# A change to a kernel

A Trainium2 kernel in raw Bass. Each change is traced through the code before it is run; then its result is given, and at the end why.

## The inputs

From the reference program:

~~~python
kernel_name = 'mk_decoder_postln_d1_seqx_r8_305cf8'
~~~

The reference program's inputs, by name, type and shape:

~~~text
x: float32 [2, 512, 128]
ctx_1024: float32 [2, 154, 128]
L0_attn_Wq: float32 [128, 128]
L0_attn_Wk: float32 [128, 128]
L0_attn_Wv: float32 [128, 128]
L0_attn_Wo: float32 [128, 128]
L0_attn_bo: float32 [128]
L0_xattn_Wq: float32 [128, 128]
L0_xattn_bq: float32 [128]
L0_xattn_Wk: float32 [128, 128]
L0_xattn_bk: float32 [128]
L0_xattn_Wv: float32 [128, 128]
L0_xattn_bv: float32 [128]
L0_xattn_Wo: float32 [128, 128]
L0_xattn_bo: float32 [128]
L0_ffn_gate_w: float32 [15, 128]
L0_ffn_fc1_w: float32 [15, 256, 128]
L0_ffn_fc1_b: float32 [15, 256]
L0_ffn_geglu_mult: float32 [15, 128]
L0_ffn_fc2_w: float32 [15, 128, 128]
L0_ffn_fc2_b: float32 [15, 128]
L0_ffn_s_fc1_w: float32 [512, 128]
L0_ffn_s_fc1_b: float32 [512]
L0_ffn_s_geglu_mult: float32 [256]
L0_ffn_s_fc2_w: float32 [128, 256]
L0_ffn_s_fc2_b: float32 [128]
~~~

## The kernel

This version passes the check below. Parts that the changes do not touch are left out, as marked.

~~~python
from contextlib import ExitStack
import concourse.bass as bass
from concourse import mybir
F32 = mybir.dt.float32
F32R = mybir.dt.float32r
BF16 = mybir.dt.bfloat16
ALU = mybir.AluOpType
ACT = mybir.ActivationFunctionType
AX = mybir.AxisListType
P = 128
D = 128
B, N = 2, 512
NT = B * N // P
TPB = N // P
H, DH = 16, 8
NS = 154
C2 = NS - P
QA = N - NS
QB0 = QA - 2 * P
QB = P - QB0
G = 4
E = 15
U = 17
LNEPS = 1e-5
EPS = 1e-6
NEG = -1e10
PAD = -3e38
SCALE = DH ** -0.5
UPL = 4
R = 4
WSPLIT = P
HK = [0,3,6,1,2,3,6,2,3,6]
XA, XB, XC, XD, XE, XF, XG, XH, XI = 5, 8, 1, 14, 0, 5, 8, 9, 1
LAG = 3
assert QB == C2 and QB0 + QB == P and U == 1 + UPL * 4
def build(nc, x, xT, ctxT, wA, boA, wqs, wks, bqs, bks, wv, bv, wo, wop, boX, gateT, w1T, b1, mult,
          w2T, b2, comb_dram, out):
    with ExitStack() as ctx:
        def sb(name, shape, dt=F32):
            return ctx.enter_context(nc.sbuf_tensor(name, shape, dt))
        def sem(name):
            return ctx.enter_context(nc.semaphore(name))
        bank = [ctx.enter_context(nc.psum_tensor(f"bank{i}", [P, 512], F32)) for i in range(8)]
        ident = sb("ident", [P, P])
        ident16 = sb("ident16", [P, P], BF16)
        identr = sb("identr", [P, P], F32R)
        headmask = sb("headmask", [P, P])
        selD = sb("selD", [P, P])
        maskf = sb("maskf", [P, 2, P])
        maskS = sb("maskS", [P, P], BF16)
        maskT = sb("maskT", [P, P], BF16)
        lomask = sb("lomask", [P, 2])
        mcol = sb("mcol", [P, 1])
        x_sb = sb("x_sb", [P, NT, D])
        xT_sb = sb("xT_sb", [P, NT * P])
        wA_sb = sb("wA_sb", [P, 4 * D])
        ctx_sb = sb("ctx_sb", [P, B * NS])
        bo_bc = sb("bo_bc", [P, 3, D])
        wqs_sb = sb("wqs_sb", [P, G, P])
        wks_sb = sb("wks_sb", [P, G, P])
        bqk_sb = sb("bqk_sb", [P, 2, G])
        wv_sb = sb("wv_sb", [P, D])
        wo_sb = sb("wo_sb", [P, D])
        wop_sb = sb("wop_sb", [P, G, D])
        gate_sb = sb("gate_sb", [P, 16])
        w1_sb = sb("w1_sb", [P, U, 2 * P])
        b1_sb = sb("b1_sb", [P, U, 2])
        mult_sb = sb("mult_sb", [P, U])
        w2_sb = sb("w2_sb", [P, U, D])
        b2_sb = sb("b2_sb", [16, D])
        ek = sb("ek", [P, 4, 2, P])
        ksb = sb("ksb", [P, NT, P])
        vsb = sb("vsb", [P, NT, P + 1])
        eq = sb("eq", [P, B, N])
        qT = sb("qT", [P, B, N])
        bd = sb("bd", [P, B, P + H])
        rden = sb("rden", [P, 4, 2, H])
        osb = sb("osb", [P, 4, 2, P])
        oT = sb("oT", [P, 2, 4, P])
        xb = sb("xb", [P, NT, D])
        y = sb("y", [P, NT, D])
        st = sb("st", [P, NT, 6])
        mv = sb("mv", [P, NT, 2])
        lnv = sb("lnv", [P, NT])
        rstd = sb("rstd", [P, NT])
        x1 = sb("x1", [P, NT, D])
        x1b = osb[:].rearrange("p i t d -> p (i t) d")
        epsc = sb("epsc", [P, 1])
        vx = sb("vx", [P, B, 2, D])
        va = sb("va", [P, B, 2, H, 32])
        mvT = sb("mvT", [P, B])
        mv_bc = sb("mv_bc", [P, B, P])
        mv_t2 = sb("mv_t2", [P, B, P])
        cb = sb("cb", [P, B, D])
        fullk = sb("fullk", [P, G, B * NS])
        fullq = fullk
        stacks = sb("stacks", [P, 2, G, B * NS], F32R)
        hisk = sb("hisk", [P, G, B * NS], F32R)
        hisq = hisk
        ks = stacks[:, 0, :, :]
        qs = stacks[:, 1, :, :]
        x1T = sb("x1T", [P, B, NS])
        mA = sb("mA", [P, B, H])
        mB = sb("mB", [P, B, H])
        mmA = sb("mmA", [P, G, P])
        mmB = sb("mmB", [P, G, P])
        pT1 = sb("pT1", [P, B, H, NS])
        pT2 = sb("pT2", [P, B, H, C2])
        oraw = sb("oraw", [P, B, G, NS])
        rdx = fullk[:].rearrange("p g (b n) -> p (g b n)", b=B).rearrange("p (b g n) -> p b g n", b=B, g=G)
        on = sb("on", [P, B, G, 2 * P])
        st2 = sb("st2", [P, NT, 6])
        mv2 = sb("mv2", [P, NT, 2])
        lnv2 = sb("lnv2", [P, NT])
        rstd2 = sb("rstd2", [P, NT])
        y2 = x_sb
        x2 = xb
        x2hi = sb("x2hi", [P, B, N], F32R)
        x2lo = sb("x2lo", [P, B, N], F32R)
        ghi = sb("ghi", [P, 16], F32R)
        glo = sb("glo", [P, 16], F32R)
        LG = E + 5
        lg = sb("lg", [P, NT, LG])
# ... lines 124 to 164 left out
        S = {n: sem(n) for n in names}
        slot_filled = [[sem(f"slot_filled{s}{j}") for j in range(UPL)] for s in range(B)]
        block = ctx.enter_context(nc.Block())
        PAIRS = [(2, 3), (6, 7), (0, 1), (4, 5)]
        POS = {t: 2 * i + j for i, pr in enumerate(PAIRS) for j, t in enumerate(pr)}
        NUMBANK = [4, 5, 0, 1]
        KSTBANK = [7, 2, 3, 6]
        WOBANK = [6, 7]
        ORDER2 = [0, 1, 4, 5, 2, 3, 6, 7]
        HALF = [ORDER2[0:4], ORDER2[4:8]]
        X2BANK = [7, 7]
        WOXBANK = [1, 5]
        OUTBANK = [4, 5]
        WALK = [(0, 7, False), (7, 15, True), (15, 22, False), (22, 30, True), (30, 2 * U, False)]
        def walk(engine, item, after={}):
            for n0, n1, loop in WALK:
                if not loop:
                    for n in range(n0, n1):
                        item(n, n // U, n % U, n)
                        for step in after.get(n, ()):
                            step()
                else:
                    with engine.Fori(0, (n1 - n0) // UPL) as i:
                        for j in range(UPL):
                            item(UPL * i + (n0 + j), n0 // U, UPL * i + (n0 + j - U * (n0 // U)), n0 + j)
        def hooks(*steps):
            after = {}
            for n, step in steps:
                after.setdefault(n, []).append(step)
            return after
        def PE_AFTER(wo_x, attended_x2, router, comb_transposes, y_transposes):
            return hooks((HK[0], lambda: wo_x(1)), (HK[1], attended_x2), (HK[2], lambda: router(1)),
                         (15, lambda: comb_transposes(1)), (20, lambda: y_transposes(0)))
        def back(n, s, u, k):
            if isinstance(n, int):
                return n - k, (n - k) // U, (n - k) % U
            return n - k, s, u - k
        def slot(k):
            return k // G, k % G
# ... lines 204 to 243 left out
        def _(pe):
# ... lines 245 to 263 left out
            def kstack(g):
                mm(bank[KSTBANK[g]][:, 0:B * NS], wks_sb[:, g, :], ctx_sb[:], start=True, stop=True).then_inc(S["kst_mm"], 1)
# ... lines 266 to 277 left out
            def num(i):
                b = PAIRS[i][0] // TPB
                pe.wait_ge(S["q_ready"], b + 1)
                pe.wait_ge(S["bdk_ready"], b + 1)
                if i == 2:
                    pe.wait_ge(S["bdk_ready"], B)
                if i < 2:
                    pe.wait_ge(S["q_ready"], i + 1)
                for j, t in enumerate(PAIRS[i]):
                    r = mm(bank[NUMBANK[i]][:, j * 256:j * 256 + P + H], qT[:, b, (t % TPB) * P:(t % TPB + 1) * P],
                           bd[:, b, :], start=True, stop=True)
                r.then_inc(S["num_mm"], 1)
            def o_transposes(i):
                pe.wait_ge(S["o_ready"], i + 1)
                if i == 0:
                    pe.wait_ge(S["c_ident"], 1)
                    pe.wait_ge(S["kst_full"], 2)
                if i == 2:
                    pe.wait_ge(S["kst_full"], 3)
                for j in range(2):
                    c = (i % 2) * 2 + j
                    r = nc.tensor.transpose(bank[2 + i // 2][:, c * P:(c + 1) * P], osb[:, i, j, :], ident[:])
                if i % 2:
                    r.then_inc(S["oT_mm"], 1)
            def wo_a(h):
                pe.wait_ge(S["oT_ready"], h + 1)
                if h == 0:
                    pe.wait_ge(S["kst_full"], 4)
                else:
                    pe.wait_ge(S["cb_ready"], 1)
                for c in range(4):
                    r = mm(bank[WOBANK[h]][:, c * P:(c + 1) * P], oT[:, h, c, :], wA_sb[:, 3 * D:4 * D], start=True, stop=True)
                r.then_inc(S["wo_mm"], 1)
# ... lines 311 to 316 left out
            for b in range(B):
                mm(bank[7][:, b:b + 1], vx[:, b, 0, :], mcol[:], start=True, stop=False)
                i = mm(bank[7][:, b:b + 1], vx[0:C2, b, 1, :], mcol[0:C2, :], start=False, stop=True)
            i.then_inc(S["mean_mm"], 1)
            o_transposes(1)
# ... lines 322 to 348 left out
            def scores(n):
# ... lines 350 to 354 left out
                for j in range(2):
                    v, g = slot(2 * c + j)
                    rows = slice(32 * v, 32 * v + 32)
                    mm(bk[:, j * NS:(j + 1) * NS], qs[rows, g, q0 + QB:q0 + NS], ks[rows, g, q0:q0 + NS],
                       start=(j == 0), stop=False, skip_group_check=True, tile_position=(32 * v, 0))
                for j in range(2):
                    v, g = slot(2 * c + j)
                    rows = slice(32 * v, 32 * v + 32)
                    b0 = 2 * NS + j * C2
                    mm(bk[0:QB, b0:b0 + C2], qs[rows, g, q0:q0 + QB], ks[rows, g, q0:q0 + C2],
                       start=False, stop=False, skip_group_check=True, tile_position=(32 * v, 0))
                mm(bk[0:QB, 2 * NS:2 * NS + 2 * C2].rearrange("p (h n) -> p h n", h=2), ident16[0:QB, 0:QB],
                   maskS[0:QB, 0:C2].unsqueeze(1).broadcast_to([QB, 2, C2]), start=False, stop=False, skip_group_check=True)
                mm(bk[:, 0:2 * NS].rearrange("p (h n) -> p h n", h=2)[:, :, C2:NS], ident16[:],
                   maskS[:].unsqueeze(1).broadcast_to([P, 2, P]), start=False, stop=True, skip_group_check=True)\
                    .then_inc(S["s_mm"], 1)
            def max_transposes(b):
                pe.wait_ge(S["mlo_ready"], 2 * (b + 1))
                if b:
                    pe.wait_ge(S["lg_ready"], 1)
                    pe.wait_ge(S["x2lo_ready"], 1)
                for g in range(G):
                    o = bank[6 + g // 2][:, (g % 2) * NS:(g % 2 + 1) * NS]
                    nc.tensor.transpose(o[:, 0:QB], mmB[0:QB, g, :], ident[0:QB, 0:QB])
                    r = nc.tensor.transpose(o[:, QB:NS], mmA[:, g, :], ident[:])
                r.then_inc(S["mt_mm"], 1)
            def scores_T(n):
# ... lines 382 to 387 left out
                for j in range(2):
                    v, g = slot(2 * c + j)
                    rows = slice(32 * v, 32 * v + 32)
                    mm(bk[:, j * NS:(j + 1) * NS], ks[rows, g, q0:q0 + P], qs[rows, g, q0:q0 + NS],
                       start=(j == 0), stop=False, skip_group_check=True, tile_position=(32 * v, 0))
                for j in range(2):
                    v, g = slot(2 * c + j)
                    rows = slice(32 * v, 32 * v + 32)
                    b0 = 2 * NS + j * C2
                    mm(bk[0:C2, b0:b0 + C2], ks[rows, g, q0 + P:q0 + NS], qs[rows, g, q0 + P:q0 + NS],
                       start=False, stop=False, skip_group_check=True, tile_position=(32 * v, 0))
                mm(bk[0:C2, 2 * NS:2 * NS + 2 * C2].rearrange("p (h n) -> p h n", h=2), ident16[0:C2, 0:C2],
                   maskT[0:C2, 0:C2].unsqueeze(1).broadcast_to([C2, 2, C2]), start=False, stop=False, skip_group_check=True)
                mm(bk[:, 0:2 * NS].rearrange("p (h n) -> p h n", h=2)[:, :, 0:P], ident16[:],
                   maskT[:].unsqueeze(1).broadcast_to([P, 2, P]), start=False, stop=True, skip_group_check=True)\
                    .then_inc(S["sT_mm"], 1)
            def pv(b, u):
                pe.wait_ge(S["p_ready"], 2 * (8 * b + 2 * u + 2))
                pe.wait_ge(S["va_ready"], 1 + 2 * B)
                if b == 1 and u == 0:
                    pe.wait_ge(S["oraw_ready"], 2)
                o = bank[4 + u // 2][:, (u % 2) * NS:(u % 2 + 1) * NS]
                for w in range(G):
                    k = G * u + w
                    mm(o[32 * w:32 * w + 32, :], va[:, b, 0, k, :], pT1[:, b, k, :], start=(u % 2 == 0), stop=False,
                       skip_group_check=True, tile_position=(0, 32 * w))
                for w in range(G):
                    k = G * u + w
                    r = mm(o[32 * w:32 * w + 32, P:NS], va[0:C2, b, 1, k, :], pT2[0:C2, b, k, :], start=False, stop=True,
                           skip_group_check=True, tile_position=(0, 32 * w))
                r.then_inc(S["pv_mm"], 1)
            def den_bc(b):
                pe.wait_ge(S["c_selD"], 1)
                for hf in range(2):
                    pe.wait_ge(S["oraw_ready"], 2 * b + hf + 1)
                    pe.wait_ge(S["cT_ready"], 1)
                    if b:
                        pe.wait_ge(S["rln_ready"], 2)
                    mm(bank[6 + hf][:, 0:2 * NS], selD[:], oraw[:, b, 2 * hf:2 * hf + 2, :].rearrange("p u n -> p (u n)"),
                       start=True, stop=True).then_inc(S["db_mm"], 1)
            def wo_x(b):
                pe.wait_ge(S["on_ready"], 2 * (b + 1))
                pe.wait_ge(S["ld_wop"], 16)
                pe.wait_ge(S["m_ready"], 32)
                if b:
                    pe.wait_ge(S["oraw_ready"], 4)
                for j in range(2):
                    o = bank[WOXBANK[b]][:, j * P:(j + 1) * P]
                    if j == 0:
                        mm(o, mv_t2[:, b, :], wo_sb[:], start=True, stop=False)
                    for u in range(G):
                        r = mm(o, on[:, b, u, j * P:(j + 1) * P], wop_sb[:, u, :], start=(u == 0 and j == 1),
                               stop=(u == G - 1))
                r.then_inc(S["wox_mm"], 1)
            def x2_transposes(s, part):
                if s:
                    pe.wait_ge(S["rln_ready"], 4)
                for c in (2 * part, 2 * part + 1):
                    pe.wait_ge(S["x2_ready"], 4 * s + c + 1)
                    r = nc.tensor.transpose(bank[X2BANK[s]][:, c * P:(c + 1) * P], x2[:, HALF[s][c], :], ident[:])
                if part:
                    r.then_inc(S["x2T_mm"], 1)
            def router(s):
                pe.wait_ge(S["x2hi_ready"], s + 1)
                pe.wait_ge(S["x2lo_ready"], s + 1)
                pe.wait_ge(S["g_lo"], 1)
                if s:
                    pe.wait_ge(S["rln_ready"], 4)
                for c in range(TPB):
                    o = bank[6][:, c * 16:(c + 1) * 16]
                    q = slice(c * P, (c + 1) * P)
                    mm(o, x2hi[:, s, q], ghi[:], start=True, stop=False)
                    mm(o, x2hi[:, s, q], glo[:], start=False, stop=False)
                    r = mm(o, x2lo[:, s, q], ghi[:], start=False, stop=True)
                r.then_inc(S["lg_mm"], 1)
            def comb_transposes(s):
                pe.wait_ge(S["comb_ready"], s + 1)
                if s == 0:
                    pe.wait_ge(S["qm_ready"], 4)
                for c in range(TPB):
                    r = nc.tensor.transpose(bank[7][0:16, c * P:(c + 1) * P], comb[:, s * TPB + c, :], ident[:])
                r.then_inc(S["cT_mm"], 1)
            for n in range(9):
                scores(n)
            max_transposes(0)
            scores(9)
            for c in range(8):
                scores_T(c)
                if c < 6:
                    scores(10 + c)
                if c >= 3 and c % 2:
                    pv(0, (c - 3) // 2)
                if c == XA:
                    pe.wait_ge(S["qm_ready"], 2)
                    x2_transposes(0, 0)
                    x2_transposes(0, 1)
                if c == XB:
                    router(0)
            if XB == 8:
                router(0)
            max_transposes(1)
            for c in range(8):
                scores_T(8 + c)
                if c == XC:
                    comb_transposes(0)
                if c == 1:
                    pv(0, 3)
                if c == 3:
                    den_bc(0)
                if c == 6:
                    wo_x(0)
                if c >= 3 and c % 2:
                    pv(1, (c - 3) // 2)
            pv(1, 3)
            den_bc(1)
            def fc1(n, s, r):
                pe.wait_ge(S["w1hi_ready"], n + 1)
                pe.wait_ge(S["w1lo_ready"], n + 1)
                pe.wait_ge(S["w1glo_ready"], n + 1)
                for part, (c, signal) in enumerate(((slice(P, 2 * P), "g_mm"), (slice(0, P), "h_mm"))):
                    bk = bank[2 * part + r % 2]
                    if r >= 2:
                        pe.wait_ge(S["gelu_done" if part == 0 else "a_ready"], n - 1)
                    mm(bk[:], w1hi[:, r % R, c], x2hi[:, s, :], start=True, stop=False)
                    mm(bk[:], w1hi[:, r % R, c], x2lo[:, s, :], start=False, stop=False)
                    mm(bk[:], w1lo[:, r % R, c], x2hi[:, s, :], start=False, stop=True).then_inc(S[signal], 1)
            def fc2(n, s, r, last=False):
                pe.wait_ge(S["w2lo_ready"], n + 1)
                pe.wait_ge(S["alo_ready"], n + 1)
                o = bank[OUTBANK[s]][:]
                mm(o, w2hi[:, r % R, :], ahi[:, r % R, :], start=False, stop=False, skip_group_check=True)
                mm(o, w2hi[:, r % R, :], alo[:, r % R, :], start=False, stop=False, skip_group_check=True)
                i = mm(o, w2lo[:, r % R, :], ahi[:, r % R, :], start=False, stop=last, skip_group_check=True)
                i.then_inc(S["fc2_mm"], 1)
            def residual(s):
                mm(bank[OUTBANK[s]][:], identr[:], x2hi[:, s, :], start=True, stop=False, skip_group_check=True)
                mm(bank[OUTBANK[s]][:], identr[:], x2lo[:, s, :], start=False, stop=False, skip_group_check=True)
            def gated_bias(s):
                pe.wait_ge(S["cT_ready"], s + 1)
                pe.wait_ge(S["ld_small"], 48)
                mm(bank[OUTBANK[s]][:], b2_sb[:], combT[:, s, :], start=False, stop=False, skip_group_check=True)
            def y_transposes(s):
                pe.wait_ge(S[f"yT{s}_ready"], 1)
                for k in range(TPB):
                    r = nc.tensor.transpose(bank[6 + s][:, k * P:(k + 1) * P], yT[:, s, k * P:(k + 1) * P], ident[:])
                r.then_inc(S["yt_mm"], 1)
            def ffn_item(n, s, u, r):
                if isinstance(n, int) and n % U == 0 and n:
                    pe.wait_ge(S["y2_ready"], 2)
                    residual(1)
                    gated_bias(1)
                fc1(n, s, r)
                if r >= LAG:
                    m, ms, _ = back(n, s, u, LAG)
                    fc2(m, ms, r - LAG, last=isinstance(m, int) and m == U - 1)
            def attended_x2():
                x2_transposes(1, 0)
                x2_transposes(1, 1)
            pe.wait_ge(S["c_ident16"], 2)
            residual(0)
            gated_bias(0)
            pe.wait_ge(S["p_ready"], 32)
            pe.wait_ge(S["y2_ready"], 1)
            walk(pe, ffn_item, PE_AFTER(wo_x, attended_x2, router, comb_transposes, y_transposes))
            for m in range(2 * U - LAG, 2 * U):
                fc2(m, 1, m, last=(m == 2 * U - 1))
            y_transposes(1)
        @block.gpsimd
        def _(pool):
            pool.memset(vsb[:, :, P:P + 1], 1.0).then_inc(S["c_misc"], 1)
            pool.memset(mcol[:], 1.0 / NS).then_inc(S["c_misc"], 1)
            pool.memset(epsc[:], LNEPS).then_inc(S["c_misc"], 1)
            pool.memset(headmask[:], 1.0).then_inc(S["c_headmask"], 1)
            pool.memset(ident[:], 0.0).then_inc(S["c_zero"], 1)
            pool.wait_ge(S["c_headmask"], 1)
            hm = headmask[:].rearrange("p (h d) -> p h d", d=DH)
            pool.affine_select(out=hm, in_=hm, compare_op=ALU.is_ge, fill=0.0, base=0,
                               pattern=[[-DH, H], [0, DH]], channel_multiplier=1).then_inc(S["c_headmask"], 1)
            pool.wait_ge(S["c_headmask"], 2)
            pool.affine_select(out=hm, in_=hm, compare_op=ALU.is_ge, fill=0.0, base=DH - 1,
                               pattern=[[DH, H], [0, DH]], channel_multiplier=-1).then_inc(S["c_headmask"], 1)
            pool.wait_ge(S["c_zero"], 1)
            pool.affine_select(out=ident[:], in_=ident[:], compare_op=ALU.not_equal, fill=1.0, base=0,
                               pattern=[[-1, P]], channel_multiplier=1).then_inc(S["c_ident"], 1)
            pool.memset(mv_t2[:], 0.0).then_inc(S["c_mvt0"], 1)
            pool.wait_ge(S["ld_x"], 16)
            pool.wait_ge(S["ld_bias"], 80)
            for t0, t1 in PAIRS:
                pool.tensor_tensor(xb[:, t0:t1 + 1, :], x_sb[:, t0:t1 + 1, :],
                                   bo_bc[:, 0:1, :].broadcast_to([P, 2, D]), ALU.add).then_inc(S["xb_ready"], 1)
            pool.memset(maskf[:], 0.0).then_inc(S["c_maskf"], 1)
            pool.memset(selD[:], 0.0).then_inc(S["c_selD0"], 1)
            pool.wait_ge(S["c_maskf"], 1)
            pool.affine_select(out=maskf[:, 0, :], in_=maskf[:, 0, :], compare_op=ALU.is_ge, fill=NEG, base=0,
                               pattern=[[-1, P]], channel_multiplier=1).then_inc(S["c_maskf"], 1)
            pool.affine_select(out=maskf[:, 1, :], in_=maskf[:, 1, :], compare_op=ALU.is_ge, fill=NEG, base=0,
                               pattern=[[1, P]], channel_multiplier=-1).then_inc(S["c_maskf"], 1)
            pool.wait_ge(S["c_selD0"], 1)
            sd = selD[:].rearrange("p (w c) -> p w c", c=32)
            pool.affine_select(out=sd, in_=sd, compare_op=ALU.not_equal, fill=1.0, base=-DH,
# ... lines 588 to 616 left out
            def w1lo_stage(n, u, r):
                pool.wait_ge(S["w1hi_ready"], n + 1)
                pool.tensor_tensor(w1lo[:, r % R, 0:WSPLIT], w1_sb[:, bass.ds(u, 1), 0:WSPLIT].rearrange("p a n -> p (a n)"),
                                   w1hi[:, r % R, 0:WSPLIT].bitcast(F32), ALU.subtract).then_inc(S["w1lo_ready"], 1)
# ... lines 621 to 643 left out
        def _(dve):
# ... lines 645 to 672 left out
            def kfull(g):
                dve.wait_ge(S["kst_mm"], g + 1)
                dve.tensor_scalar(fullk[:, g, :], bank[KSTBANK[g]][:, 0:B * NS], bqk_sb[:, 1, g:g + 1], None, add_)                    .then_inc(S["kst_full"], 1)
            def normalise(i):
                dve.wait_ge(S["num_mm"], i + 1)
                o = bank[NUMBANK[i]][:].rearrange("p (t n) -> p t n", t=2)
                dve.tensor_scalar(rden[:, i, :, :], o[:, :, P:P + H], EPS, None, add_).then_inc(S["den_ready"], 1)
                dve.wait_ge(S["den_ready"], i + 1)
                dve.reciprocal(rden[:, i, :, :], rden[:, i, :, :]).then_inc(S["rden_ready"], 1)
                dve.wait_ge(S["rden_ready"], i + 1)
                dve.tensor_tensor(osb[:, i, :, :].rearrange("p t (h d) -> p t h d", h=H),
                                  o[:, :, 0:P].rearrange("p t (h d) -> p t h d", h=H),
                                  rden[:, i, :, :].unsqueeze(3).broadcast_to([P, 2, H, DH]), mul_).then_inc(S["o_ready"], 1)
# ... lines 686 to 701 left out
            def stats(src, st_, mv_, tiles, n0, s_st, s_mv):
                for t in tiles:
                    dve.bn_stats(st_[:, t, :], src(t)).then_inc(S[s_st], 1)
                for n, t in enumerate(tiles):
                    dve.wait_ge(S[s_st], n0 + n + 1)
                    dve.bn_aggr(mv_[:, t, :], st_[:, t, :]).then_inc(S[s_mv], 1)
            def apply(dst, src, mv_, rs, tiles, signal):
                for t in tiles:
                    dve.tensor_scalar(dst[:, t, :], src(t), mv_[:, t, 0:1], rs[:, t:t + 1], sub_, mul_).then_inc(S[signal], 1)
            def first_norm(h):
                dve.wait_ge(S["wo_mm"], h + 1)
                for q in range(2):
                    i = 2 * h + q
                    t = PAIRS[i][0]
                    dve.wait_ge(S["xb_ready"], i + 1)
                    dve.tensor_tensor(y[:, t:t + 2, :], bank[WOBANK[h]][:, q * 256:(q + 1) * 256].rearrange("p (t d) -> p t d", t=2),
                                      xb[:, t:t + 2, :], add_).then_inc(S["y_ready"], 1)
                dve.wait_ge(S["y_ready"], 2 * h + 2)
                stats(lambda t: y[:, t, :], st, mv, PAIRS[2 * h] + PAIRS[2 * h + 1], 4 * h, "st_done", "mv_ready")
            def first_apply(h):
                dve.wait_ge(S["rstd_ready"], h + 1)
                apply(x1, lambda t: y[:, t, :], mv, rstd, PAIRS[2 * h] + PAIRS[2 * h + 1], "x1_ready")
# ... lines 724 to 740 left out
            def maxima(n):
                b, c = divmod(n, 8)
                bk = bank[n % 2]
                dve.wait_ge(S["s_mm"], n + 1)
                dve.tensor_reduce(mA[:, b, 2 * c:2 * c + 2], bk[:, 0:2 * NS].rearrange("p (h n) -> p h n", h=2), AX.X, ALU.max)                    .then_inc(S["m_ready"], 1)
                dve.tensor_reduce(mB[0:QB, b, 2 * c:2 * c + 2], bk[0:QB, 2 * NS:2 * NS + 2 * C2].rearrange("p (h n) -> p h n", h=2),
                                  AX.X, ALU.max).then_inc(S["m_ready"], 1)
# ... lines 748 to 767 left out
            def second_norm(tiles, n0):
                stats(lambda t: y2[:, t, :], st2, mv2, tiles, n0, "st2_done", "mv2_ready")
            def second_apply(tiles, n):
                dve.wait_ge(S["rstd2_ready"], n)
                apply(x2, lambda t: y2[:, t, :], mv2, rstd2, tiles, "x2_ready")
            def w1glo_stage(n, u, r):
                dve.wait_ge(S["w1hi_ready"], n + 1)
                dve.tensor_tensor(w1lo[:, r % R, WSPLIT:], w1_sb[:, bass.ds(u, 1), WSPLIT:].rearrange("p a n -> p (a n)"),
                                  w1hi[:, r % R, WSPLIT:].bitcast(F32), sub_).then_inc(S["w1glo_ready"], 1)
            def b1g_stage(n, u, r):
                dve.tensor_copy(b1g[:, r % R:r % R + 1], b1_sb[:, bass.ds(u, 1), 1:2].rearrange("p a b -> p (a b)"))\
                    .then_inc(S["b1g_ready"], 1)
            def w2lo_stage(n, u, r):
                dve.wait_ge(S["w2hi_ready"], n + 1)
                dve.scalar_tensor_tensor(out=w2lo[:, r % R, :], in0=w2_sb[:, bass.ds(u, 1), :].rearrange("p a n -> p (a n)"),
                                         scalar=mult_sb[:, bass.ds(u, 1)], in1=w2hi[:, r % R, :].bitcast(F32), op0=mul_, op1=sub_)\
                    .then_inc(S["w2lo_ready"], 1)
            def o_normalise(b):
                dve.wait_ge(S["c_on0"], 1)
                for hf in range(2):
                    dve.wait_ge(S["rdx_ready"], 2 * b + hf + 1)
                    dve.tensor_tensor(on[:, b, 2 * hf:2 * hf + 2, QB0:2 * P], oraw[:, b, 2 * hf:2 * hf + 2, :],
                                      rdx[:, b, 2 * hf:2 * hf + 2, :], mul_).then_inc(S["on_ready"], 1)
            def attended(b, apply_=True):
                dve.wait_ge(S["wox_mm"], b + 1)
                dve.wait_ge(S["x1b_ready"], 2 * b + 2)
                t = b * TPB + 2
                dve.tensor_tensor(y2[:, t:t + 2, :], bank[WOXBANK[b]][:, 0:2 * P].rearrange("p (t d) -> p t d", t=2), x1b[:, t:t + 2, :], add_)                    .then_inc(S["y2_ready"], 1)
                dve.wait_ge(S["y2_ready"], b + 1)
                second_norm((t, t + 1), 4 + 2 * b)
                if apply_:
                    second_apply((t, t + 1), 2 + b)
            def x2_split(b):
                dve.wait_ge(S["x2hi_ready"], b + 1)
                dve.tensor_tensor(x2lo[:, b, :], bank[X2BANK[b]][:], x2hi[:, b, :].bitcast(F32), sub_).then_inc(S["x2lo_ready"], 1)
            def gates_logits(b):
                T = slice(b * TPB, (b + 1) * TPB)
                dve.wait_ge(S["lg_mm"], b + 1)
                dve.wait_ge(S["c_lg0"], 2)
                dve.tensor_copy(lg[:, T, 0:E], bank[6][:, 0:TPB * 16].rearrange("p (t e) -> p t e", e=16)[:, :, 0:E])                    .then_inc(S["lg_ready"], 1)
            def gates(b):
                T = slice(b * TPB, (b + 1) * TPB)
                dve.wait_ge(S["lg_ready"], b + 1)
                for t in range(b * TPB, (b + 1) * TPB):
                    dve.max(top[:, t, :], lg[:, t, 0:E]).then_inc(S["top_ready"], 1)
                dve.wait_ge(S["top_ready"], TPB * (b + 1))
                dve.tensor_copy(vals[:, T, 0:3], top[:, T, 0:3]).then_inc(S["vals_ready"], 1)
                dve.tensor_tensor(dl[:, T, :], lg[:, T, 0:E], top[:, T, 0:1].broadcast_to([P, TPB, E]), sub_).then_inc(S["dl_ready"], 1)
                dve.wait_ge(S["vals_ready"], b + 1)
                for t in range(b * TPB, (b + 1) * TPB):
                    dve.match_replace(rep[:, t, :], vals[:, t, :], lg[:, t, :], PAD).then_inc(S["rep_ready"], 1)
                dve.wait_ge(S["rep_ready"], TPB * (b + 1))
                dve.tensor_tensor(sel[:, T, :], rep[:, T, 0:E], lg[:, T, 0:E], ALU.not_equal).then_inc(S["sel_ready"], 1)
                dve.wait_ge(S["el_ready"], b + 1)
                dve.wait_ge(S["sel_ready"], b + 1)
                dve.tensor_tensor(em[:, T, :], el[:, T, :], sel[:, T, :], mul_).then_inc(S["em_ready"], 1)
                dve.tensor_reduce(zs[:, T], el[:, T, :], AX.X, add_).then_inc(S["zs_ready"], 1)
                dve.wait_ge(S["em_ready"], b + 1)
                dve.tensor_reduce(s3[:, T], em[:, T, :], AX.X, add_).then_inc(S["s3_ready"], 1)
                dve.wait_ge(S["s3_ready"], b + 1)
                dve.wait_ge(S["zs_ready"], b + 1)
                dve.scalar_tensor_tensor(out=dn[:, T], in0=zs[:, T], scalar=1e-20, in1=s3[:, T], op0=mul_, op1=add_)                    .then_inc(S["dn_ready"], 1)
                dve.wait_ge(S["dn_ready"], b + 1)
                dve.reciprocal(rd[:, T], dn[:, T]).then_inc(S["rd_ready"], 1)
                dve.wait_ge(S["rd_ready"], b + 1)
                dve.wait_ge(S["c_comb0"], 1)
                dve.tensor_tensor(comb[:, T, 0:E], em[:, T, :], rd[:, T].unsqueeze(2).broadcast_to([P, TPB, E]), mul_)                    .then_inc(S["comb_ready"], 1)
            for n in range(8):
                maxima(n)
                if n == 4:
                    dve.wait_ge(S["ld_gate"], 16)
                    dve.wait_ge(S["c_gate0"], 1)
                    dve.tensor_copy(ghi[:], gate_sb[:]).then_inc(S["g_hi"], 1)
                    dve.wait_ge(S["g_hi"], 1)
                    dve.tensor_tensor(glo[:], gate_sb[:], ghi[:].bitcast(F32), sub_).then_inc(S["g_lo"], 1)
                    dve.tensor_copy(identr[:], ident[:]).then_inc(S["c_ident16"], 1)
            maxima_split(0, 0)
            maxima(8)
            maxima_split(0, 1)
            for n in range(9, 16):
                maxima(n)
                if n == 9:
                    dve.wait_ge(S["y2a_ready"], 4)
                    second_norm((0, 1, 4, 5), 0)
                if n == 10:
                    second_apply((0, 1, 4, 5), 1)
                if n == XD:
                    x2_split(0)
            maxima_split(1, 0)
            if XE == 0:
                gates_logits(0)
            maxima_split(1, 1)
            if XE == 1:
                gates_logits(0)
            gates(0)
            dve.wait_ge(S["ld_small"], 48)
            dve.wait_ge(S["ld_w1"], 16)
            dve.wait_ge(S["ld_w2"], 16)
            b1g_stage(0, 0, 0)
            b1g_stage(1, 1, 1)
            for n in range(R):
                w1glo_stage(n, n, n)
                w2lo_stage(n, n, n)
            o_normalise(0)
            attended(0)
            o_normalise(1)
            def act_product(n, u, r):
                dve.wait_ge(S["gc_ready"], n + 1)
                dve.wait_ge(S["h_mm"], n + 1)
                if r >= 2:
                    dve.wait_ge(S["alo_ready"], n - 1)
                dve.scalar_tensor_tensor(out=a[:, r % 2, :], in0=bank[2 + r % 2][:],
                                         scalar=b1_sb[:, bass.ds(u, 1), 0:1].rearrange("p a b -> p (a b)"),
                                         in1=gl[:, r % 2, :], op0=add_, op1=mul_).then_inc(S["a_ready"], 1)
            def act_lo(n, r):
                dve.wait_ge(S["ahi_ready"], n + 1)
                dve.tensor_tensor(alo[:, r % R, :], a[:, r % 2, :], ahi[:, r % R, :].bitcast(F32), sub_)\
                    .then_inc(S["alo_ready"], 1)
            def dve_item(n, s, u, r):
                static = isinstance(n, int)
                if r >= 1:
                    m, _, mu = back(n, s, u, 1)
                    act_product(m, mu, r - 1)
                if r >= 2:
                    m, _, mu = back(n, s, u, 2)
                    act_lo(m, r - 2)
                if r >= 2:
                    m, _, mu = back(n, s, u, 2)
                    if r - 2 >= R:
                        w2lo_stage(m, mu, r - 2)
                    if not static or n + 2 < 2 * U:
                        m, _, mu = back(n, s, u, -2)
                        w1glo_stage(m, mu, r + 2)
                        dve.wait_ge(S["gelu_done"], n - 1)
                if not static or n + 2 < 2 * U:
                    m, _, mu = back(n, s, u, -2)
                    b1g_stage(m, mu, r + 2)
            def third_norm(b):
                dve.wait_ge(S["yt_mm"], b + 1)
                T = range(b * TPB, (b + 1) * TPB)
                src = lambda t: bank[6 + t // TPB][:, (t % TPB) * P:(t % TPB + 1) * P]
                stats(src, st3, mv3, T, 4 * b, "st3_done", "mv3_ready")
            def third_apply(b):
                T = range(b * TPB, (b + 1) * TPB)
                src = lambda t: bank[6 + t // TPB][:, (t % TPB) * P:(t % TPB + 1) * P]
                dve.wait_ge(S["rstd3_ready"], b + 1)
                apply(res, src, mv3, rstd3, T, "res_ready")
            walk(dve, dve_item, hooks((HK[3], lambda: attended(1, apply_=False)), (HK[4], lambda: second_apply((6, 7), 3)),
                                      (HK[5], lambda: x2_split(1)), (HK[6], lambda: (gates_logits(1), gates(1))), (21, lambda: third_norm(0))))
            n = 2 * U - 1
            act_lo(n - 1, n - 1)
            w2lo_stage(n - 1, U - 2, n - 1)
            w2lo_stage(n, U - 1, n)
            act_product(n, U - 1, n)
            act_lo(n, n)
            third_apply(0)
            third_norm(1)
            third_apply(1)
        @block.scalar
        def _(act):
            def A(out, in_, f, **kw):
                return nc.scalar.activation(out, in_, f, **kw)
            act.preload_act_table_set("natural_log_exp_and_others")
            for b in range(B):
                act.dma_start(xT_sb[:, b * N:(b + 1) * N], xT[:, b * N:(b + 1) * N]).then_inc(S[f"ld_xT{b}"], 16)
            for i in range(4):
                o = bank[i][:].rearrange("p (t n) -> p t n", t=2)
                act.wait_ge(S["kv_mm"], i + 1)
                A(ek[:, i, :, :], o[:, :, 0:P], ACT.Exp).then_inc(S["ek_done"], 1)
                A(vsb[:, 2 * i:2 * i + 2, 0:P], o[:, :, P:2 * P], ACT.Copy).then_inc(S["v_ready"], 1)
            for b in range(B):
                act.wait_ge(S["q_mm"], b + 1)
                A(eq[:, b, :], bank[4 + b][:], ACT.Exp).then_inc(S["eq_done"], 1)
            def rsqrt(mv_view, ln_view, rs_view, n, names):
                act.wait_ge(S["c_misc"], 3)
                A(ln_view, mv_view, ACT.Ln, bias=epsc[:, 0:1]).then_inc(S[names[0]], 1)
                act.wait_ge(S[names[0]], n)
                A(rs_view, ln_view, ACT.Exp, scale=-0.5).then_inc(S[names[1]], 1)
            def tiles_of(tensor, k0):
                return tensor[:].rearrange("p (b k) -> p b k", b=B)[:, :, k0:k0 + 2]
            def var_of(tensor, k0):
                return tensor[:].rearrange("p (b k) s -> p b k s", b=B)[:, :, k0:k0 + 2, 1]
            for h in range(2):
                act.wait_ge(S["oT_mm"], h + 1)
                A(oT[:, h, :, :].rearrange("p c n -> p (c n)"), bank[2 + h][:], ACT.Copy).then_inc(S["oT_ready"], 1)
            act.wait_ge(S["mv_ready"], 4)
            rsqrt(var_of(mv, 2), tiles_of(lnv, 2), tiles_of(rstd, 2), 1, ("lnv_done", "rstd_ready"))
            for b in range(B):
                act.wait_ge(S["x1T_mm"], b + 1)
                A(x1T[:, b, :], bank[4 + b][:, QB0:2 * P], ACT.Copy).then_inc(S["x1T_ready"], 1)
            act.wait_ge(S["mv_ready"], 8)
            rsqrt(var_of(mv, 0), tiles_of(lnv, 0), tiles_of(rstd, 0), 2, ("lnv_done", "rstd_ready"))
            act.wait_ge(S["lomask_ready"], 2)
            for g in range(G):
                act.wait_ge(S["qst_full"], g + 1)
                A(hisq[:, g, :], fullq[:, g, :], ACT.Copy, scale=lomask[:, 0:1]).then_inc(S["qst_his"], 1)
            def probabilities(n):
                b, c = divmod(n, 8)
                bk = bank[2 + n % 2]
                act.wait_ge(S["sT_mm"], n + 1)
                A(pT1[:, b, 2 * c:2 * c + 2, :], bk[:, 0:2 * NS].rearrange("p (h n) -> p h n", h=2), ACT.Exp).then_inc(S["p_ready"], 1)
                A(pT2[0:C2, b, 2 * c:2 * c + 2, :], bk[0:C2, 2 * NS:2 * NS + 2 * C2].rearrange("p (h n) -> p h n", h=2), ACT.Exp)                    .then_inc(S["p_ready"], 1)
            def o_copy(b, hf):
                act.wait_ge(S["pv_mm"], 4 * b + 2 * hf + 2)
                A(oraw[:, b, 2 * hf:2 * hf + 2, :], bank[4 + hf][:, 0:2 * NS].rearrange("p (u n) -> p u n", u=2), ACT.Copy)                    .then_inc(S["oraw_ready"], 1)
            def attended_rsqrt(b):
                t = slice(b * TPB + 2, b * TPB + 4)
                act.wait_ge(S["mv2_ready"], 6 + 2 * b)
                rsqrt(mv2[:, t, 1], lnv2[:, t], rstd2[:, t], 2 + b, ("lnv2_done", "rstd2_ready"))
            def x2_hi(b):
                act.wait_ge(S["x2T_mm"], b + 1)
                A(x2hi[:, b, :], bank[X2BANK[b]][:], ACT.Copy).then_inc(S["x2hi_ready"], 1)
            def gate_exp(b):
                T = slice(b * TPB, (b + 1) * TPB)
                act.wait_ge(S["dl_ready"], b + 1)
                A(el[:, T, :], dl[:, T, :], ACT.Exp).then_inc(S["el_ready"], 1)
            def comb_copy(s):
                act.wait_ge(S["cT_mm"], s + 1)
                A(combT[:, s, :], bank[7][0:16, :], ACT.Copy).then_inc(S["cT_ready"], 1)
            def den_inverse(b):
                for hf in range(2):
                    act.wait_ge(S["db_mm"], 2 * b + hf + 1)
                    if b == 0:
                        act.wait_ge(S["qs_ready"], G)
                    A(rdx[:, b, 2 * hf:2 * hf + 2, :], bank[6 + hf][:, 0:2 * NS].rearrange("p (u n) -> p u n", u=2), ACT.Ln)\
                        .then_inc(S["rln_ready"], 1)
                for hf in range(2):
                    act.wait_ge(S["rln_ready"], 2 * b + hf + 1)
                    A(rdx[:, b, 2 * hf:2 * hf + 2, :], rdx[:, b, 2 * hf:2 * hf + 2, :], ACT.Exp, scale=-1.0)\
                        .then_inc(S["rdx_ready"], 1)
            def w1hi_stage(u, r):
                A(w1hi[:, r % R, :], w1_sb[:, bass.ds(u, 1), :].rearrange("p a n -> p (a n)"), ACT.Copy).then_inc(S["w1hi_ready"], 1)
            def w2hi_stage(u, r):
                A(w2hi[:, r % R, :], w2_sb[:, bass.ds(u, 1), :].rearrange("p a n -> p (a n)"), ACT.Copy,
                  scale=mult_sb[:, bass.ds(u, 1)]).then_inc(S["w2hi_ready"], 1)
            for n in range(16):
                probabilities(n)
                if n == XI:
                    act.wait_ge(S["mv2_ready"], 4)
                    rsqrt(var_of(mv2, 0), tiles_of(lnv2, 0), tiles_of(rstd2, 0), 1, ("lnv2_done", "rstd2_ready"))
                if n == XF:
                    x2_hi(0)
                if n == XG:
                    gate_exp(0)
                if n == XH:
                    comb_copy(0)
                if n == 7:
                    o_copy(0, 0)
                if n == 7:
                    act.wait_ge(S["ld_w1"], 16)
                    act.wait_ge(S["ld_w2"], 16)
                    act.wait_ge(S["ld_small"], 48)
                    for r in range(R):
                        w1hi_stage(r, r)
                        w2hi_stage(r, r)
                if n == 9:
                    o_copy(0, 1)
                if n == 11:
                    den_inverse(0)
                if n == 14:
                    attended_rsqrt(0)
            o_copy(1, 0)
            o_copy(1, 1)
            den_inverse(1)
            def gelu(n, r):
                act.wait_ge(S["g_mm"], n + 1)
                act.wait_ge(S["b1g_ready"], n + 1)
                A(gl[:, r % 2, :], bank[r % 2][:], ACT.Gelu, bias=b1g[:, r % R:r % R + 1]).then_inc(S["gelu_done"], 1)
            def act_hi(n, r):
                act.wait_ge(S["a_ready"], n + 1)
                if r >= R:
                    act.wait_ge(S["fc2_mm"], n - R + 1)
                A(ahi[:, r % R, :], a[:, r % 2, :], ACT.Copy).then_inc(S["ahi_ready"], 1)
            def act_item(n, s, u, r):
                if r >= 2:
                    m, _, mu = back(n, s, u, 2)
                    act_hi(m, r - 2)
                    if r - 2 >= R:
                        w2hi_stage(mu, r - 2)
                gelu(n, r)
                if r >= 2 and (not isinstance(n, int) or n + 2 < 2 * U):
                    _, _, mu = back(n, s, u, -2)
                    w1hi_stage(mu, r + 2)
            def with_exp_table(step):
                act.preload_act_table_set("natural_log_exp_and_others")
                step()
                act.preload_act_table_set("gelu_and_others")
            def yT_copy():
                act.wait_ge(S["fc2_mm"], U)
                A(yT[:, 0, :], bank[OUTBANK[0]][:], ACT.Copy).then_inc(S["yT0_ready"], 1)
            def third_rsqrt(b):
                t = slice(b * TPB, (b + 1) * TPB)
                act.wait_ge(S["mv3_ready"], 4 * b + 4)
                rsqrt(mv3[:, t, 1], lnv3[:, t], rstd3[:, t], b + 1, ("lnv3_done", "rstd3_ready"))
            def comb_copy_store():
                comb_copy(1)
                act.wait_ge(S["cT_ready"], 2)
                act.dma_start(comb_dram[:, 1, :], combT[0:E, 1, :]).then_inc(S["comb_stored1"], 16)
            act.preload_act_table_set("gelu_and_others")
            walk(act, act_item, hooks((HK[7], lambda: with_exp_table(lambda: attended_rsqrt(1))), (HK[8], lambda: x2_hi(1)),
                                      (HK[9], lambda: with_exp_table(lambda: gate_exp(1))), (15, comb_copy_store),
                                      (20, yT_copy)))
            m = 2 * U - 1
            act_hi(m - 1, m - 1)
            w2hi_stage(U - 2, m - 1)
            w2hi_stage(U - 1, m)
            act.preload_act_table_set("natural_log_exp_and_others")
            act_hi(m, m)
            third_rsqrt(0)
            act.wait_ge(S["fc2_mm"], 2 * U)
            A(yT[:, 1, :], bank[OUTBANK[1]][:], ACT.Copy).then_inc(S["yT1_ready"], 1)
            third_rsqrt(1)
def kernel(**inputs):
    import numpy as np
    import concourse.bacc as bacc
    from concourse.bass_utils import run_bass_kernel_spmd as run
    I = {k: np.asarray(v) for k, v in inputs.items()}
    c = np.ascontiguousarray
    def stacked(w, last):
        w = w.reshape(w.shape[:-1] + (G, G, 1, DH))
        w = np.concatenate([w, w, w, np.broadcast_to(np.asarray(last, w.dtype), w.shape)], axis=-2)
        return w.reshape(w.shape[:-4] + (G, P))
    none, ones = np.zeros(DH), np.arange(DH) < 2
    wq, wk = I["L0_xattn_Wq"], I["L0_xattn_Wk"]
    wo = I["L0_xattn_Wo"]
    wop = np.zeros((G, 32, G, D), wo.dtype)
    wop[:, 0:DH, :, :] = wo.reshape(G, G, DH, D).transpose(0, 2, 1, 3)
    f1, s1 = I["L0_ffn_fc1_w"], I["L0_ffn_s_fc1_w"]
    s1 = s1.reshape(2, 2, P, D).transpose(1, 0, 2, 3).reshape(2, 2 * P, D)
    sb1 = I["L0_ffn_s_fc1_b"].reshape(2, 2, P).transpose(1, 0, 2)
    f2, s2 = I["L0_ffn_fc2_w"], I["L0_ffn_s_fc2_w"]
    s2 = s2.reshape(D, 2, P).transpose(1, 0, 2)
    arrays = {
        "x": c(I["x"]),
        "xT": c(I["x"].transpose(2, 0, 1).reshape(D, B * N)),
        "ctxT": c(I["ctx_1024"].transpose(2, 0, 1).reshape(D, B * NS)),
        "wA": c(np.concatenate([I["L0_attn_W" + n].T for n in "qkvo"], axis=1)),
        "boA": c(I["L0_attn_bo"]),
        "wqs": c(stacked(wq, none)),
        "wks": c(stacked(wk, none)),
        "bqs": c(stacked(I["L0_xattn_bq"], none).T),
        "bks": c(stacked(I["L0_xattn_bk"], ones).T),
        "wv": c(I["L0_xattn_Wv"]),
        "bv": c(I["L0_xattn_bv"]),
        "wo": c(wo),
        "wop": c(wop.reshape(P, G, D)),
        "boX": c(I["L0_xattn_bo"]),
        "gateT": c(I["L0_ffn_gate_w"].T),
        "w1T": c(np.concatenate([s1, f1]).transpose(2, 0, 1)),
        "b1": c(np.concatenate([sb1, I["L0_ffn_fc1_b"].reshape(E, 2, P)]).transpose(2, 0, 1)),
        "mult": c(np.concatenate([I["L0_ffn_s_geglu_mult"].reshape(2, P), I["L0_ffn_geglu_mult"]]).T),
        "w2T": c(np.concatenate([s2, f2]).transpose(2, 0, 1)),
        "b2": c(np.concatenate([I["L0_ffn_fc2_b"], I["L0_ffn_s_fc2_b"][None]])),
    }
    nc = bacc.Bacc("TRN2", target_bir_lowering=False, num_devices=1)
    args = {n: nc.dram_tensor(n + "_d", v.shape, mybir.dt.from_np(v.dtype), kind="ExternalInput").ap() for n, v in arrays.items()}
    comb_dram = nc.dram_tensor("comb_d", (E, B, N), F32, kind="Internal").ap()
    out = nc.dram_tensor("out_d", (B, N, D), F32, kind="ExternalOutput").ap()
# ... lines 1126 to 1129 left out
~~~

## The check

Each version is built for the chip and then run in the instruction-level simulator with its race detector on. The run must end, and the outputs must be finite and agree with the reference within bounds. A version can fail by a data race, a semaphore race, a deadlock, NaN or inf, wrong values, a read of memory that it has not written, or a refusal by the build. The simulator fills memory that was never written with NaN and refuses most reads of bytes that still belong to an earlier tile.

## Change 1, to the kernel above

~~~diff
--- before.py
+++ after.py
@@ -30,7 +30,7 @@
 R = 4
 WSPLIT = P
 HK = [0,3,6,1,2,3,6,2,3,6]
-XA, XB, XC, XD, XE, XF, XG, XH, XI = 5, 8, 1, 14, 0, 5, 8, 9, 1
+XA, XB, XC, XD, XE, XF, XG, XH, XI, XJ, XK = 5, 8, 3, 14, 0, 5, 8, 11, 1, 7, 15
 LAG = 3
 assert QB == C2 and QB0 + QB == P and U == 1 + UPL * 4
 def build(nc, x, xT, ctxT, wA, boA, wqs, wks, bqs, bks, wv, bv, wo, wop, boX, gateT, w1T, b1, mult,
@@ -494,7 +494,7 @@
                     pv(0, 3)
                 if c == 3:
                     den_bc(0)
-                if c == 6:
+                if c == XJ:
                     wo_x(0)
                 if c >= 3 and c % 2:
                     pv(1, (c - 3) // 2)
@@ -869,8 +869,12 @@
                 w1glo_stage(n, n, n)
                 w2lo_stage(n, n, n)
             o_normalise(0)
-            attended(0)
+            attended(0, apply_=False)
+            if XK < 17:
+                second_apply((2, 3), 2)
             o_normalise(1)
+            if XK == 17:
+                second_apply((2, 3), 2)
             def act_product(n, u, r):
                 dve.wait_ge(S["gc_ready"], n + 1)
                 dve.wait_ge(S["h_mm"], n + 1)
@@ -1024,11 +1028,15 @@
                     o_copy(0, 1)
                 if n == 11:
                     den_inverse(0)
-                if n == 14:
+                if n == XK:
                     attended_rsqrt(0)
             o_copy(1, 0)
             o_copy(1, 1)
+            if XK == 16:
+                attended_rsqrt(0)
             den_inverse(1)
+            if XK == 17:
+                attended_rsqrt(0)
             def gelu(n, r):
                 act.wait_ge(S["g_mm"], n + 1)
                 act.wait_ge(S["b1g_ready"], n + 1)
~~~

### Trace

1. The diff, in order.
- Constants: `XC` goes 1 to 3 and `XH` goes 9 to 11. `XJ = 7` and `XK = 15` are new.
- PE: `wo_x(0)` moves from c == 6 to c == 7. It touches bank 1, `wox_mm`, `on_ready`, `ld_wop` and `m_ready`.
- DVE: `attended(0)` becomes `attended(0, apply_=False)` plus `second_apply((2, 3), 2)`. The `XK == 17` branch is dead.
- ACT: `attended_rsqrt(0)` moves from n == 14 to n == 15. The `XK == 16` and `XK == 17` branches are dead.
- Through `XC` and `XH`: `comb_transposes(0)` (bank 7, `cT_mm`) and `comb_copy(0)` (`combT`, `cT_ready`) run later.

2. Does the later `comb_transposes(0)` come before everything on PE that needs it? In the second loop the `if c == XC` test stands before `if c == 3: den_bc(0)`. At c = 3 the issue order is scores_T(11), comb_transposes(0), den_bc(0), pv(1, 0). `den_bc(0)` waits `cT_ready >= 1`, which `comb_copy(0)` raises after waiting `cT_mm >= 1`. The transposes stand just before that wait in PE's stream, so PE does not block ahead of its own producer.

3. Does ACT reach `comb_copy(0)` while PE waits in `den_bc(0)`? ACT runs it at n = 11, after probabilities(11), which needs `sT_mm >= 12`. scores_T(11) is the twelfth increment and is issued before PE stops. The earlier ACT stops are these:
- n = 8: gate_exp(0) needs `dl_ready >= 1`.
- n = 9: o_copy(0, 1) needs `pv_mm >= 4`, and pv(0, 3) is issued at c = 1. pv(0, 3) needs `p_ready >= 16`, reached after probabilities(7).

Within n = 11, the `XH` test precedes `if n == 11: den_inverse(0)`. ACT raises `cT_ready` to 1 first and then waits `db_mm >= 1` and `>= 2`. The reverse order would have locked the two engines; the printed order closes this.

4. Can `comb_ready >= 1` arrive? DVE issues gates(0) after maxima_split(1, 1). gates(0) waits `el_ready >= 1` from ACT n = 8, which needs scores_T(8), issued after max_transposes(1). max_transposes(1) needs `lg_ready >= 1`, raised by gates_logits(0) between the two splits, and `x2lo_ready >= 1` from n = 14 on DVE. Its `mlo_ready >= 4` producer is in maxima_split, whose body is left out; neither move touches that relation. Nothing in gates(0) waits for cT, pv or db, so no loop passes through the moved call.

5. Bank 7 in the new window: x2_hi(0) and x2_split(0) read it, covered by `x2lo_ready` before max_transposes(1). The maxima_split readers are covered by `qm_ready >= 4` inside comb_transposes(0). The following writer is den_bc(0) with hf = 1, behind `cT_ready >= 1`, so the ACT read of `bank[7][0:16]` is complete. For hf = 0 on bank 6, PE has already passed `qm_ready >= 4`. The only calls between the old and new places are pv(0, 3), scores_T(10) and scores_T(11), on banks 5, 2 and 3. The PSUM collision rule in the Trainium skill concerns one bank and quadrant; none of those calls uses bank 7.

6. Did those calls lean on the waits that moved past them? The old `comb_ready` wait implied ACT had finished n = 8, that is `p_ready` of 18. pv(0, 3) carries its own `p_ready >= 16` and `va_ready` waits. It writes the second half of bank 5, and pv(0, 2) at first-loop c = 7 already wrote that bank with start=True; pv(0, 3) uses start=False on clear columns. scores_T(10) and scores_T(11) reuse banks 2 and 3; their opening lines are left out. The same function runs for c = 0..7 of batch 0 with no comb_transposes there, and scores_T(8) and scores_T(9) already preceded the old call. No printed line shows a dependency on the moved wait.

7. wo_x(0) at c = 7: the order becomes scores_T(14), scores_T(15), wo_x(0), pv(1, 2), pv(1, 3). It waits `on_ready >= 2`. o_normalise(0) follows `rdx_ready >= 2`, which den_inverse(0) gives at ACT n = 11 after two `db_mm` increments from c = 3. DVE first passes the four w1glo/w2lo stages, fed by ACT n = 7. Bank 1 was last read by maxima(15), covered by `m_ready >= 32`. Only scores_T(15), on bank 3, now runs ahead, and wo_x's waits concern bank 1, `on` and weights.

8. Could ACT and PE lock around wo_x(0)? ACT n = 15 runs probabilities(15), needing `sT_mm >= 16`, and scores_T(15) stands before wo_x(0). attended_rsqrt(0) then needs `mv2_ready >= 6`, which comes from attended(0) after `wox_mm >= 1`. PE needs nothing later from ACT for wo_x(0). pv(1, 2) needs `p_ready >= 28`, and pv(1, 3) needs 32, raised by probabilities(15) before the rsqrt. The chain runs PE, DVE, ACT, DVE without returning.

9. DVE split: in `attended`, b = 0 gives t = 2, and the default path called `second_apply((2, 3), 2 + 0)`. With `XK = 15 < 17` the same call, tiles and count are issued in the same position. `rstd2_ready >= 2` is met by the second rsqrt; the first was at n = 1. `lnv2_done` is waited at 2 as before. The DVE stream is unchanged instruction for instruction.

10. After that DVE wait, o_normalise(1) needs `rdx_ready >= 3`. ACT follows n = 15 with o_copy(1, 0) (`pv_mm >= 6`, pv(1, 1) at c = 5), o_copy(1, 1) (`pv_mm >= 8`) and den_inverse(1) (`db_mm >= 3`). den_bc(1) waits `rln_ready >= 2`, already raised at n = 11, and `oraw_ready >= 3` and `>= 4`. Every value is reached.

11. Who frees bank 1 for fc1? PE waits `y2_ready >= 1` before the walk, and attended(0) still raises it after reading bank 1. `gated_bias(0)` waits `cT_ready >= 1`, long satisfied. OUTBANK[0] is bank 4, and `residual(0)` follows den_bc(1), whose `oraw_ready >= 3` covers the reader of bank 4. Both are unchanged.

12. Counters: `cT_mm`, `cT_ready`, `wox_mm` and `rstd2_ready` keep one incrementing engine each, with the same totals and order. Readers of `combT` batch 0 in the omitted lines see the same count later. The bytes are written once, so lateness alone does not unorder them.

13. Weighing: no certain or possible fault was found. The riskiest place is the bank 7 handover at c = 3, where transposes, an ACT copy and den_bc(0) follow closely. `pe.wait_ge(S["cT_ready"], 1)` closes it, together with the test order at n = 11. The remaining doubt is the omitted opening of scores_T and the omitted consumers of `cT_ready`. The forecast is a pass.

Verdict before the run: it passes the check (chance of passing: 93 in 100).

### Result

The version passed the check.

## Why change 1 passed

A near version deadlocked:

~~~text
DeadlockException: Deadlock detected!
simulate(): machine quiescent with 11 timeline(s) still parked — deadlock:
  Core 0: PE waits for ACT, ACT waits for PE.
  The program has branches, so an instruction said to be still to come may never run.
  Core 0: PE is stuck at I-602 (Matmult, kernel.py:426): cT_ready (Sem222) is 0 and must be >= 1. ACT I-2721 (Activation, kernel.py:933) would add 1, but comes 8 instructions after I-2708, where ACT is stuck; 1 more instruction would add to it.
[cut]
~~~

From that version to this one:

~~~diff
--- before.py
+++ after.py
@@ -31,5 +31,5 @@
 WSPLIT = P
 HK = [0,3,6,1,2,3,6,2,3,6]
-XA, XB, XC, XD, XE, XF, XG, XH, XI, XJ, XK = 5, 8, 3, 14, 0, 5, 8, 12, 1, 5, 14
+XA, XB, XC, XD, XE, XF, XG, XH, XI, XJ, XK = 5, 8, 3, 14, 0, 5, 8, 11, 1, 7, 15
 LAG = 3
 assert QB == C2 and QB0 + QB == P and U == 1 + UPL * 4
~~~

The easiest place to break is a PE and ACT handshake around bank 7. With `XC` = 3, PE issues `comb_transposes(0)` and then `den_bc(0)`, which holds at `pe.wait_ge(S["cT_ready"], 1)` before its first matmul. Only `comb_copy(0)` on ACT gives that first increment. ACT must therefore reach it before `den_inverse(0)`, which waits `act.wait_ge(S["db_mm"], 2 * b + hf + 1)` for the matmul PE is holding back.

`XH` = 11 puts both calls in the same trip. The test `if n == XH:` stands above `if n == 11:`, so `comb_copy(0)` comes first. PE has already issued the transposes for `cT_mm`, and `cT_ready` becomes 1.

The near version had `XH` = 12, so the copy fell after `den_inverse(0)`. Its message shows exactly that: PE stuck on `cT_ready` 0 while ACT I-2721, which would add 1, comes 8 instructions after I-2708, where ACT is stuck. I-2708 is likely a wait just before the first Ln of `den_inverse(0)`; the printed part does not name what it waits for. `XJ` and `XK` also differ, but neither supplies `cT_ready`.

The rule comes from the code and the message: on an in-order stream, an increment that another engine needs must precede a wait on that engine's answer.

On a chip. No chip run of this version is shown, and a pass in the simulator leaves that open.

The trace in hindsight. The forecast was right. Step 3 decided it: it put `comb_copy(0)` ahead of `den_inverse(0)` at n = 11 and said the reverse order would lock the engines, which the near version's run bears out.

Step 3 is false where it says "The earlier ACT stops are these" and lists only n = 8 and n = 9. ACT also waits at n = 1 for `mv2_ready`, at n = 5 for `x2T_mm`, and at n = 7 for `pv_mm >= 2` and three loads. None changes the finding.

Steps 4, 5 and 6 rest partly on left-out lines: the `mlo_ready` and `qm_ready` producers in `maxima_split`, and the opening of `scores_T`. The pass settles for the simulator the doubts in step 13 about that opening and the unseen `cT_ready` consumers.

To carry over. When a copy that answers PE is moved later in ACT's loop, check that it still precedes every ACT wait for work PE issues only after that answer, including the order of `if` tests within one trip.
